# Field-pair scoring tower in raw Bass: ordering of the embedding preparation list, depth of the product and partial-sum buffers with their waits, and a marker in the gather loop

A Trainium2 kernel in raw Bass, reviewed for correctness before it was run.

## The reference

~~~python
import numpy as np
import jax
import jax.numpy as jnp
def _softmax(x, axis=-1):
    return jax.nn.softmax(x, axis=axis)
def _gelu(x):
    return jax.nn.gelu(x, approximate=True)
def _silu(x):
    return jax.nn.silu(x)
def _sigmoid(x):
    return jax.nn.sigmoid(x)
def _layernorm(x, axis=-1, eps=1e-05):
    m = jnp.mean(x, axis=axis, keepdims=True)
    v = jnp.var(x, axis=axis, keepdims=True)
    return (x - m) / jnp.sqrt(v + eps)
def _scatter_add(tgt, idx, src, axis=0):
    return tgt.at[idx].add(src)
def _segment_sum(src, seg, n):
    return jax.ops.segment_sum(src, seg, n)
kernel_name = 'mk_dlrm_tower_d1_rec_r8_9e22c7'
def setup_inputs(seed: int=0):
    np.random.seed(seed)
    _w = jnp.asarray
    def _rec_inputs():
        import jax
        import jax.numpy as jnp
        _tk = jax.random.key(seed)
        dense_ctx = jax.random.normal(jax.random.fold_in(_tk, 190), (2048, 16), jnp.float32)
        ids = jnp.stack([jax.random.randint(jax.random.fold_in(_tk, 200 + f), (2048,), 0, v, jnp.int32) for f, v in enumerate([1250, 1250, 12500, 1250, 1250, 12500, 1000, 12500, 1250, 12500, 1250, 125000, 12500, 125000, 1250, 12500, 125000, 125000, 12500, 125000, 1250, 1250, 12500, 1000, 12500, 125000, 1000, 12500, 1250, 12500, 1000, 1250, 1000, 12500, 1000, 1000, 1250, 12500, 1250, 1000])], axis=1)
        tbl_0 = 0.05 * jax.random.normal(jax.random.fold_in(_tk, 500 + 0), (1250, 32), jnp.float32)
        tbl_1 = 0.05 * jax.random.normal(jax.random.fold_in(_tk, 500 + 1), (1250, 32), jnp.float32)
        tbl_2 = 0.05 * jax.random.normal(jax.random.fold_in(_tk, 500 + 2), (12500, 32), jnp.float32)
        tbl_3 = 0.05 * jax.random.normal(jax.random.fold_in(_tk, 500 + 3), (1250, 32), jnp.float32)
        tbl_4 = 0.05 * jax.random.normal(jax.random.fold_in(_tk, 500 + 4), (1250, 32), jnp.float32)
        tbl_5 = 0.05 * jax.random.normal(jax.random.fold_in(_tk, 500 + 5), (12500, 32), jnp.float32)
        tbl_6 = 0.05 * jax.random.normal(jax.random.fold_in(_tk, 500 + 6), (1000, 32), jnp.float32)
        tbl_7 = 0.05 * jax.random.normal(jax.random.fold_in(_tk, 500 + 7), (12500, 32), jnp.float32)
        tbl_8 = 0.05 * jax.random.normal(jax.random.fold_in(_tk, 500 + 8), (1250, 32), jnp.float32)
        tbl_9 = 0.05 * jax.random.normal(jax.random.fold_in(_tk, 500 + 9), (12500, 32), jnp.float32)
        tbl_10 = 0.05 * jax.random.normal(jax.random.fold_in(_tk, 500 + 10), (1250, 32), jnp.float32)
        tbl_11 = 0.05 * jax.random.normal(jax.random.fold_in(_tk, 500 + 11), (125000, 32), jnp.float32)
        tbl_12 = 0.05 * jax.random.normal(jax.random.fold_in(_tk, 500 + 12), (12500, 32), jnp.float32)
        tbl_13 = 0.05 * jax.random.normal(jax.random.fold_in(_tk, 500 + 13), (125000, 32), jnp.float32)
        tbl_14 = 0.05 * jax.random.normal(jax.random.fold_in(_tk, 500 + 14), (1250, 32), jnp.float32)
        tbl_15 = 0.05 * jax.random.normal(jax.random.fold_in(_tk, 500 + 15), (12500, 32), jnp.float32)
        tbl_16 = 0.05 * jax.random.normal(jax.random.fold_in(_tk, 500 + 16), (125000, 32), jnp.float32)
        tbl_17 = 0.05 * jax.random.normal(jax.random.fold_in(_tk, 500 + 17), (125000, 32), jnp.float32)
        tbl_18 = 0.05 * jax.random.normal(jax.random.fold_in(_tk, 500 + 18), (12500, 32), jnp.float32)
        tbl_19 = 0.05 * jax.random.normal(jax.random.fold_in(_tk, 500 + 19), (125000, 32), jnp.float32)
        tbl_20 = 0.05 * jax.random.normal(jax.random.fold_in(_tk, 500 + 20), (1250, 32), jnp.float32)
        tbl_21 = 0.05 * jax.random.normal(jax.random.fold_in(_tk, 500 + 21), (1250, 32), jnp.float32)
        tbl_22 = 0.05 * jax.random.normal(jax.random.fold_in(_tk, 500 + 22), (12500, 32), jnp.float32)
        tbl_23 = 0.05 * jax.random.normal(jax.random.fold_in(_tk, 500 + 23), (1000, 32), jnp.float32)
        tbl_24 = 0.05 * jax.random.normal(jax.random.fold_in(_tk, 500 + 24), (12500, 32), jnp.float32)
        tbl_25 = 0.05 * jax.random.normal(jax.random.fold_in(_tk, 500 + 25), (125000, 32), jnp.float32)
        tbl_26 = 0.05 * jax.random.normal(jax.random.fold_in(_tk, 500 + 26), (1000, 32), jnp.float32)
        tbl_27 = 0.05 * jax.random.normal(jax.random.fold_in(_tk, 500 + 27), (12500, 32), jnp.float32)
        tbl_28 = 0.05 * jax.random.normal(jax.random.fold_in(_tk, 500 + 28), (1250, 32), jnp.float32)
        tbl_29 = 0.05 * jax.random.normal(jax.random.fold_in(_tk, 500 + 29), (12500, 32), jnp.float32)
        tbl_30 = 0.05 * jax.random.normal(jax.random.fold_in(_tk, 500 + 30), (1000, 32), jnp.float32)
        tbl_31 = 0.05 * jax.random.normal(jax.random.fold_in(_tk, 500 + 31), (1250, 32), jnp.float32)
        tbl_32 = 0.05 * jax.random.normal(jax.random.fold_in(_tk, 500 + 32), (1000, 32), jnp.float32)
        tbl_33 = 0.05 * jax.random.normal(jax.random.fold_in(_tk, 500 + 33), (12500, 32), jnp.float32)
        tbl_34 = 0.05 * jax.random.normal(jax.random.fold_in(_tk, 500 + 34), (1000, 32), jnp.float32)
        tbl_35 = 0.05 * jax.random.normal(jax.random.fold_in(_tk, 500 + 35), (1000, 32), jnp.float32)
        tbl_36 = 0.05 * jax.random.normal(jax.random.fold_in(_tk, 500 + 36), (1250, 32), jnp.float32)
        tbl_37 = 0.05 * jax.random.normal(jax.random.fold_in(_tk, 500 + 37), (12500, 32), jnp.float32)
        tbl_38 = 0.05 * jax.random.normal(jax.random.fold_in(_tk, 500 + 38), (1250, 32), jnp.float32)
        tbl_39 = 0.05 * jax.random.normal(jax.random.fold_in(_tk, 500 + 39), (1000, 32), jnp.float32)
        _rk = jax.random.fold_in(_tk, 7)
        W_top1 = 0.0354441 * jax.random.normal(jax.random.fold_in(_tk, 801), (796, 512), jnp.float32)
        W_top2 = 0.0441942 * jax.random.normal(jax.random.fold_in(_tk, 802), (512, 256), jnp.float32)
        W_top3 = 0.0625 * jax.random.normal(jax.random.fold_in(_tk, 803), (256, 1), jnp.float32)
        b_top1 = jnp.zeros((512,), jnp.float32)
        b_top2 = jnp.zeros((256,), jnp.float32)
        return (dense_ctx, ids, tbl_0, tbl_1, tbl_2, tbl_3, tbl_4, tbl_5, tbl_6, tbl_7, tbl_8, tbl_9, tbl_10, tbl_11, tbl_12, tbl_13, tbl_14, tbl_15, tbl_16, tbl_17, tbl_18, tbl_19, tbl_20, tbl_21, tbl_22, tbl_23, tbl_24, tbl_25, tbl_26, tbl_27, tbl_28, tbl_29, tbl_30, tbl_31, tbl_32, tbl_33, tbl_34, tbl_35, tbl_36, tbl_37, tbl_38, tbl_39, W_top1, b_top1, W_top2, b_top2, W_top3)
    dense_ctx, ids, tbl_0, tbl_1, tbl_2, tbl_3, tbl_4, tbl_5, tbl_6, tbl_7, tbl_8, tbl_9, tbl_10, tbl_11, tbl_12, tbl_13, tbl_14, tbl_15, tbl_16, tbl_17, tbl_18, tbl_19, tbl_20, tbl_21, tbl_22, tbl_23, tbl_24, tbl_25, tbl_26, tbl_27, tbl_28, tbl_29, tbl_30, tbl_31, tbl_32, tbl_33, tbl_34, tbl_35, tbl_36, tbl_37, tbl_38, tbl_39, W_top1, b_top1, W_top2, b_top2, W_top3 = _rec_inputs()
    def _L0_rec_setup():
        import jax, jax.numpy as jnp
        import numpy as np
        NUM_FIELDS = 40
        _I_IDX, _J_IDX = np.triu_indices(NUM_FIELDS, k=1)
        key = jax.random.key(seed)
        k1, k2 = jax.random.split(key)
        batch, num_fields, embed_dim = (1024, NUM_FIELDS, 32)
        num_interactions = num_fields * (num_fields - 1) // 2
        embeddings = jax.random.normal(k1, (batch, num_fields, embed_dim), dtype=jnp.float32)
        W = jax.random.normal(k2, (num_interactions, embed_dim, embed_dim), dtype=jnp.float32)
        return {'embeddings': embeddings, 'W': W}
    _L0_rec_all = _L0_rec_setup()
    _L0_rec_in = {k: v for k, v in _L0_rec_all.items() if k in ('W',)}
    del _L0_rec_all
    return {'dense_ctx': dense_ctx, 'ids': ids, 'tbl_0': tbl_0, 'tbl_1': tbl_1, 'tbl_2': tbl_2, 'tbl_3': tbl_3, 'tbl_4': tbl_4, 'tbl_5': tbl_5, 'tbl_6': tbl_6, 'tbl_7': tbl_7, 'tbl_8': tbl_8, 'tbl_9': tbl_9, 'tbl_10': tbl_10, 'tbl_11': tbl_11, 'tbl_12': tbl_12, 'tbl_13': tbl_13, 'tbl_14': tbl_14, 'tbl_15': tbl_15, 'tbl_16': tbl_16, 'tbl_17': tbl_17, 'tbl_18': tbl_18, 'tbl_19': tbl_19, 'tbl_20': tbl_20, 'tbl_21': tbl_21, 'tbl_22': tbl_22, 'tbl_23': tbl_23, 'tbl_24': tbl_24, 'tbl_25': tbl_25, 'tbl_26': tbl_26, 'tbl_27': tbl_27, 'tbl_28': tbl_28, 'tbl_29': tbl_29, 'tbl_30': tbl_30, 'tbl_31': tbl_31, 'tbl_32': tbl_32, 'tbl_33': tbl_33, 'tbl_34': tbl_34, 'tbl_35': tbl_35, 'tbl_36': tbl_36, 'tbl_37': tbl_37, 'tbl_38': tbl_38, 'tbl_39': tbl_39, 'W_top1': W_top1, 'b_top1': b_top1, 'W_top2': W_top2, 'b_top2': b_top2, 'W_top3': W_top3, 'L0_rec_W': _L0_rec_in['W']}
def reference(dense_ctx, ids, tbl_0, tbl_1, tbl_2, tbl_3, tbl_4, tbl_5, tbl_6, tbl_7, tbl_8, tbl_9, tbl_10, tbl_11, tbl_12, tbl_13, tbl_14, tbl_15, tbl_16, tbl_17, tbl_18, tbl_19, tbl_20, tbl_21, tbl_22, tbl_23, tbl_24, tbl_25, tbl_26, tbl_27, tbl_28, tbl_29, tbl_30, tbl_31, tbl_32, tbl_33, tbl_34, tbl_35, tbl_36, tbl_37, tbl_38, tbl_39, W_top1, b_top1, W_top2, b_top2, W_top3, L0_rec_W):
    import jax
    import jax.numpy as jnp
    def _L0_rec_ref(embeddings, W):
        import jax, jax.numpy as jnp
        import numpy as np
        NUM_FIELDS = 40
        _I_IDX, _J_IDX = np.triu_indices(NUM_FIELDS, k=1)
        vi = embeddings[:, _I_IDX, :]
        vj = embeddings[:, _J_IDX, :]
        return jnp.einsum('bke,kef,bkf->bk', vi, W, vj)
    e = jnp.stack([tbl_0[ids[:, 0]], tbl_1[ids[:, 1]], tbl_2[ids[:, 2]], tbl_3[ids[:, 3]], tbl_4[ids[:, 4]], tbl_5[ids[:, 5]], tbl_6[ids[:, 6]], tbl_7[ids[:, 7]], tbl_8[ids[:, 8]], tbl_9[ids[:, 9]], tbl_10[ids[:, 10]], tbl_11[ids[:, 11]], tbl_12[ids[:, 12]], tbl_13[ids[:, 13]], tbl_14[ids[:, 14]], tbl_15[ids[:, 15]], tbl_16[ids[:, 16]], tbl_17[ids[:, 17]], tbl_18[ids[:, 18]], tbl_19[ids[:, 19]], tbl_20[ids[:, 20]], tbl_21[ids[:, 21]], tbl_22[ids[:, 22]], tbl_23[ids[:, 23]], tbl_24[ids[:, 24]], tbl_25[ids[:, 25]], tbl_26[ids[:, 26]], tbl_27[ids[:, 27]], tbl_28[ids[:, 28]], tbl_29[ids[:, 29]], tbl_30[ids[:, 30]], tbl_31[ids[:, 31]], tbl_32[ids[:, 32]], tbl_33[ids[:, 33]], tbl_34[ids[:, 34]], tbl_35[ids[:, 35]], tbl_36[ids[:, 36]], tbl_37[ids[:, 37]], tbl_38[ids[:, 38]], tbl_39[ids[:, 39]]], axis=1)
    z = _L0_rec_ref(e, L0_rec_W)
    z = z.reshape(z.shape[0], -1)
    h = jnp.concatenate([z, dense_ctx], axis=1)
    h = jnp.maximum(h @ W_top1 + b_top1, 0.0)
    h = jnp.maximum(h @ W_top2 + b_top2, 0.0)
    y = h @ W_top3
    return y
_drawn_inputs = setup_inputs
def setup_inputs(seed=0):
    import zlib
    import numpy as np
    out = dict(_drawn_inputs(seed))
    spreads = {'b_top1': (0.0, 0.1), 'b_top2': (0.0, 0.1)}
    factors = {}
    for name, (base, spread) in spreads.items():
        noise = np.random.default_rng([zlib.crc32(name.encode()), seed]).standard_normal(out[name].shape)
        drawn = base * np.exp(spread * noise) if base else spread * noise
        out[name] = jnp.asarray(drawn.astype(out[name].dtype))
    for name, factor in factors.items():
        out[name] = (out[name] * factor).astype(out[name].dtype)
    return out
~~~

## The kernel before

This version deadlocked:

~~~text
DeadlockException: Deadlock detected!
simulate(): machine quiescent with 14 timeline(s) still parked — deadlock:
  core 0 I-2859: parked on SemWait { wait: SyncWait { sync_type: semaphore, id: 115, ant_name: Some("v_transposed"), wait_mode: sem_ge_imm, wait_value: Some(2), wait_reg: None }, receive_overhead_ns: 8 }
  core 0 I-2861: parked on DeviceAcquire { device: Engine { engine: Activation, component: WAIT_STAGE }, role: OTHER, parts: DeviceParts { mask: 65535, mode: 0 } }
  core 0 I-3559: parked on SemWait { wait: SyncWait { sync_type: semaphore, id: 119, ant_name: Some("a_ready"), wait_mode: sem_ge_imm, wait_value: Some(2), wait_reg: None }, receive_overhead_ns: 7 }
  core 0 I-3561: parked on DeviceAcquire { device: Engine { engine: DVE, component: WAIT_STAGE }, role: OTHER, parts: DeviceParts { mask: 65535, mode: 0 } }
  core 0 I-3563: parked on DeviceAcquire { device: Engine { engine: DVE, component: WAIT_STAGE }, role: OTHER, parts: DeviceParts { mask: 65535, mode: 0 } }
  core 0 I-3565: parked on DeviceAcquire { device: Engine { engine: DVE, component: WAIT_STAGE }, role: OTHER, parts: DeviceParts { mask: 65535, mode: 0 } }
  core 0 I-3567: parked on DeviceAcquire { device: Engine { engine: DVE, component: WAIT_STAGE }, role: OTHER, parts: DeviceParts { mask: 65535, mode: 0 } }
  core 0 I-3569: parked on DeviceAcquire { device: Engine { engine: DVE, component: WAIT_STAGE }, role: OTHER, parts: DeviceParts { mask: 65535, mode: 0 } }
[cut]
~~~

~~~python
from contextlib import ExitStack
import concourse.bass as bass
from concourse import mybir
F32 = mybir.dt.float32
F32R = mybir.dt.float32r
I32 = mybir.dt.int32
ALU = mybir.AluOpType
ACT = mybir.ActivationFunctionType
P = 128
BATCH, FIELDS, EMB = 2048, 40, 32
DENSE = 16
H1, H2 = 512, 256
CHUNK = 256
TILES = CHUNK // P
CHUNKS = BATCH // CHUNK
GROUP = 8
GROUPS = FIELDS // GROUP
LO = P // GROUP
HI = EMB // LO
SOURCES = FIELDS // 2
ORDER = [1, 0] + list(range(2, SOURCES))
QUADS = [(n, m, t, 2 * m % GROUP == 0 and t == 2 * m // GROUP)
         for n, m in enumerate(ORDER) for t in range(2 * m // GROUP + 1)]
NQ = len(QUADS)
START = [min(q for q, x in enumerate(QUADS) if x[0] == n) for n in range(SOURCES)]
END = [max(q for q, x in enumerate(QUADS) if x[0] == n) for n in range(SOURCES)]
G_START = [START[GROUP // 2 * g] for g in range(GROUPS)]
G_LAST = [max(q for q, x in enumerate(QUADS) if x[2] == g) for g in range(GROUPS)]
BLOCKS = [(q, s, h) for q, x in enumerate(QUADS) for s in range(2) if s or not x[3] for h in range(HI)]
BLOCK_AT = {b: n for n, b in enumerate(BLOCKS)}
NB = len(BLOCKS)
PIECE = 8
PIECES = -(-NB // PIECE)
ZQ = P // GROUP
Z_TILES = -(-NQ // ZQ)
Z_END = [min(ZQ * (k + 1), NQ) for k in range(Z_TILES)]
DENSE_ROW = GROUP * (NQ % ZQ)
O1, O2 = H1 // P, H2 // P
LAG = 3
T1_AT = 3
T2_AT = 8
T3_AT = 17
assert NQ % 6 == 0 and DENSE_ROW % 32 == 0 and DENSE_ROW + DENSE <= P and DENSE_ROW
def field_prep():
    prep = []
    for n in range(SOURCES):
        back = START[n - 1] if n else START[-1] - NQ
        if n % (GROUP // 2) == 0:
            prep.append((START[n] - 3, "V", n // (GROUP // 2)))
            prep.append((START[n] - 2, "E", n))
        else:
            prep.append((max(back, START[n] - 3), "E", n))
    return prep
PREP = field_prep()
def prep_at(pos):
    for place, (p, kind, i) in enumerate(PREP):
        if p == pos:
            yield 0, kind, i, place
        if p + NQ == pos:
            yield 1, kind, i, place
def splits_at(pos):
    for g in range(GROUPS):
        if G_START[g] - 4 == pos:
            yield 0, g
        if G_START[g] - 4 + NQ == pos:
            yield 1, g
def pieces_at(pos):
    def upto(p):
        last = min(p + 4, NQ - 1)
        return BLOCK_AT[(last, 1, HI - 1)] // PIECE + 1
    return range(upto(pos - 1) if pos else 0, upto(pos))
def build(nc, ids, tables, w, dense, w1, b1, w2, b2, w3, ident, staircase, out):
    with ExitStack() as ctx:
        def sb(name, shape, dt=F32):
            return ctx.enter_context(nc.sbuf_tensor(name, shape, dt))
        def psum(name, shape):
            return ctx.enter_context(nc.psum_tensor(name, shape, F32))
        def sem(name):
            return ctx.enter_context(nc.semaphore(name))
        w_sb = sb("w_sb", [P, NB, P])
        stage = sb("stage", [P, 2, PIECE * P])
        ids_all = sb("ids_all", [P, CHUNKS * TILES * FIELDS], I32)
        ids_now = sb("ids_now", [P, TILES, FIELDS], I32)
        raw = sb("raw", [P, TILES, FIELDS, EMB])
        hl = sb("hl", [P, 2, TILES, GROUP, 2, EMB])
        et = sb("et", [P, 2, 2, CHUNK])
        v = sb("v", [P, GROUPS, HI, CHUNK])
        prod = sb("prod", [P, 2, 2, HI, CHUNK])
        s_sb = sb("s_sb", [P, 3, 2, CHUNK])
        zt = sb("zt", [P, 2, 2, CHUNK])
        w1_sb = sb("w1_sb", [P, Z_TILES, 2, H1])
        w2_sb = sb("w2_sb", [P, O1, H2])
        w3_sb = sb("w3_sb", [P, O2])
        b1_sb = sb("b1_sb", [P, O1])
        b2_sb = sb("b2_sb", [P, O2])
        h1_sb = sb("h1_sb", [P, O1, CHUNK])
        h2_sb = sb("h2_sb", [P, O2, CHUNK])
        y_sb = sb("y_sb", [1, CHUNK])
        id_sb = sb("id_sb", [P, P])
        stair = sb("stair", [P, 2 * P - GROUP])
        a_ps = psum("a_ps", [P, 2, 2, HI, CHUNK])
        z_ps = psum("z_ps", [P, 2, CHUNK])
        t_ps = psum("t_ps", [P, 2, CHUNK])
        h_ps = psum("h_ps", [P, O1, CHUNK])
        const_in = sem("const_in")
        ids_in = sem("ids_in")
        top_in = sem("top_in")
        w_in = [sem(f"w_in{i}") for i in range(2)]
        ids_copied = sem("ids_copied")
        gathered = [sem(f"gathered{g}") for g in range(GROUPS)]
        w_rounded = sem("w_rounded")
        w_ready = sem("w_ready")
        h_split = sem("h_split")
        l_split = sem("l_split")
        v_transposed = sem("v_transposed")
        e_transposed = sem("e_transposed")
        v_ready = sem("v_ready")
        e_ready = sem("e_ready")
        a_ready = sem("a_ready")
        multiplied = sem("multiplied")
        s_ready = sem("s_ready")
        summed = sem("summed")
        z_ready = sem("z_ready")
        dense_in = sem("dense_in")
        top1_done = sem("top1_done")
        h1_ready = sem("h1_ready")
        top2_done = sem("top2_done")
        h2_ready = sem("h2_ready")
        top3_done = sem("top3_done")
        y_ready = sem("y_ready")
        y_out = sem("y_out")
        def chunks(eng, body, tail):
            body(0, True, False)
            with eng.Fori(1, CHUNKS - 1) as c:
                body(c, False, False)
            body(CHUNKS - 1, False, True)
            tail(CHUNKS)
        block = ctx.enter_context(nc.Block())
        @block.sync
        def _(sp):
            sp.dma_start(ids_all[:], ids).then_inc(ids_in, 16)
            for p in range(PIECES):
                if p >= 2:
                    sp.wait_ge(w_ready, p - 1)
                n = min(PIECE, NB - p * PIECE) * P
                for copy in range(4):
                    sp.dma_start(stage[32 * copy:32 * copy + 32, p % 2, 0:n],
                                 w[:, p * PIECE * P:p * PIECE * P + n]).then_inc(w_in[p % 2], 16)
            def dense_of(c):
                sp.wait_ge(top1_done, c * Z_TILES + 2)
                sp.dma_start(zt[DENSE_ROW:DENSE_ROW + DENSE, 1, 0, :],
                             dense[:, bass.ds(c * CHUNK, CHUNK)]).then_inc(dense_in, 16)
            def result_of(c):
                sp.wait_ge(y_ready, c + 1)
                sp.dma_start(out[:, bass.ds(c * CHUNK, CHUNK)], y_sb[:]).then_inc(y_out, 16)
            dense_of(0)
            with sp.Fori(1, CHUNKS) as c:
                result_of(c - 1)
                dense_of(c)
            result_of(CHUNKS - 1)
            sp.wait_ge(y_out, 16 * CHUNKS)
        @block.gpsimd
        def _(pool):
            def body(c, first):
                if not first:
                    for g in range(GROUPS):
                        pool.wait_ge(gathered[g], 16 * TILES * GROUP * c)
                nc.gpsimd.tensor_copy(ids_now[:].rearrange("p t f -> p (t f)"),
                                      ids_all[:, bass.ds(c * TILES * FIELDS, TILES * FIELDS)]).then_inc(ids_copied, 1)
                pool.wait_ge(ids_copied, c + 1)
                for g in range(GROUPS):
                    if not first:
                        pool.wait_ge(l_split, GROUPS * (c - 1) + g + 1)
                        pool.wait_ge(v_transposed, GROUPS * (c - 1) + g + 1)
                    for t in range(TILES):
                        for f in range(GROUP * g, GROUP * g + GROUP):
                            pool.indirect_dma_start(
                                out=raw[:, t, f, :], out_offset=None, in_=tables[f],
                                in_offset=bass.IndirectOffsetOnAxis(ap=ids_now[:, t, f:f + 1], axis=0),
                            ).then_inc(gathered[g], 16)
            pool.wait_ge(ids_in, 16)
            body(0, True)
            with pool.Fori(1, CHUNKS) as c:
                body(c, False)
        @block.tensor
        def _(pe):
            mm = nc.tensor.matmul
            def transposes(c, kind, i, place, first):
                if not (first and place == 0):
                    k = PREP[place - 1][1]
                    idx = PREP[place - 1][2]
                    cc = c if place else c - 1
                    if k == "V":
                        pe.wait_ge(v_ready, GROUPS * cc + idx + 1)
                    else:
                        pe.wait_ge(e_ready, SOURCES * cc + idx + 1)
                if kind == "V":
                    pe.wait_ge(gathered[i], 16 * TILES * GROUP * (c + 1))
                    for h in range(HI):
                        for t in range(TILES):
                            fields = raw[:, t, GROUP * i:GROUP * i + GROUP, :].rearrange("p f e -> p (f e)")
                            last = nc.tensor.transpose(
                                t_ps[:, h, P * t:P * t + P],
                                fields[:, h::HI], id_sb[:])
                    last.then_inc(v_transposed, 1)
                else:
                    g = ORDER[i] * 2 // GROUP
                    pe.wait_ge(l_split, GROUPS * c + g + 1)
                    j = 2 * ORDER[i] % GROUP
                    for t in range(TILES):
                        pair = hl[:, g % 2, t, j:j + 2].rearrange("p j s e -> p (j s e)")
                        last = nc.tensor.transpose(t_ps[:, 0, P * t:P * t + P], pair, id_sb[:])
                    last.then_inc(e_transposed, 1)
            def a_of(c, q, first):
                n, m, t, half = QUADS[q]
                if not (first and q < 2):
                    pe.wait_ge(multiplied, NQ * c + q - 1)
                if q == START[n]:
                    pe.wait_ge(e_ready, SOURCES * c + n + 1)
                if first:
                    pe.wait_ge(w_ready, BLOCK_AT[(q, 1, HI - 1)] // PIECE + 1)
                for s in range(half, 2):
                    for h in range(HI):
                        last = mm(a_ps[:, q % 2, s, h, :],
                                  w_sb[:, BLOCK_AT[(q, s, h)], :].bitcast(F32R),
                                  et[:, n % 2, s, :].bitcast(F32R), start=True, stop=True)
                last.then_inc(a_ready, 1)
            def sum_of(c, q, first):
                half = int(QUADS[q][3])
                pe.wait_ge(s_ready, NQ * c + q + 1)
                k = q // ZQ
                if q % ZQ == 0 and not (first and k == 0):
                    pe.wait_ge(z_ready, Z_TILES * c + k)
                at = P - GROUP - GROUP * (q % ZQ)
                mm(z_ps[:, half:2, :], stair[:, at:at + P], s_sb[:, q % 3, half:2, :],
                   start=q % ZQ == 0, stop=q + 1 == Z_END[k], skip_group_check=True).then_inc(summed, 1)
            def top1(c, k, unit, first):
                s, o = divmod(unit, O1)
                if unit == 0:
                    pe.wait_ge(z_ready, Z_TILES * c + k + 1)
                    if k == 0:
                        if first:
                            pe.wait_ge(top_in, 16 * 5)
                        else:
                            pe.wait_ge(y_ready, c)
                    if k == Z_TILES - 1:
                        pe.wait_ge(dense_in, 16 * (c + 1))
                rows = P if k < Z_TILES - 1 else DENSE_ROW if s else DENSE_ROW + DENSE
                last = mm(h_ps[:, o, :], w1_sb[0:rows, k, s, P * o:P * o + P], zt[0:rows, k % 2, s, :],
                          start=k == 0 and s == 0 and o % 2 == 0, stop=k == Z_TILES - 1 and s == 1,
                          skip_group_check=True)
                if unit == 2 * O1 - 1:
                    last.then_inc(top1_done, 1)
            def top2(c, unit):
                o, k = divmod(unit, O1)
                if unit == 0:
                    pe.wait_ge(h1_ready, O1 * (c + 1))
                last = mm(h_ps[:, o, :], w2_sb[:, k, P * o:P * o + P], h1_sb[:, k, :],
                          start=k == 0, stop=k == O1 - 1)
                if k == O1 - 1:
                    last.then_inc(top2_done, 1)
            def top3(c):
                pe.wait_ge(h2_ready, O2 * (c + 1))
                for k in range(O2):
                    last = mm(h_ps[0:1, 2, :], w3_sb[:, k:k + 1], h2_sb[:, k, :], start=k == 0, stop=k == O2 - 1)
                last.then_inc(top3_done, 1)
            def rest(c, pos, first):
                if pos < LAG:
                    sum_of(c - 1, NQ + pos - LAG, False)
                for unit in range(2 * O1):
                    if pos == T1_AT + unit // 2:
                        top1(c - 1, Z_TILES - 1, unit, False)
                if T2_AT <= pos < T2_AT + O1 * O2:
                    top2(c - 1, pos - T2_AT)
                if pos == T3_AT:
                    top3(c - 1)
            def body(c, first, final):
                if first:
                    for p, kind, i in PREP:
                        if p < 0:
                            transposes(0, kind, i, PREP.index((p, kind, i)), True)
                for pos in range(NQ):
                    for ahead, kind, i, place in prep_at(pos):
                        if not (ahead and final):
                            transposes(c + ahead, kind, i, place, False)
                    a_of(c, pos, first)
                    if not first:
                        rest(c, pos, first)
                    if pos >= LAG:
                        sum_of(c, pos - LAG, first)
                    for k in range(Z_TILES - 1):
                        unit = pos - (Z_END[k] + T1_AT)
                        if 0 <= unit < 2 * O1:
                            top1(c, k, unit, first)
            def tail(c):
                for pos in range(T3_AT + 1):
                    rest(c, pos, False)
            pe.wait_ge(const_in, 32)
            chunks(pe, body, tail)
        @block.scalar
        def _(act):
            copy = nc.scalar.activation
            def split_hi(c, g, first):
                act.wait_ge(gathered[g], 16 * TILES * GROUP * (c + 1))
                n = GROUP // 2 * (g - 1) if g >= 2 else 0
                if g >= 2:
                    act.wait_ge(e_transposed, SOURCES * c + n)
                elif not first:
                    act.wait_ge(e_transposed, SOURCES * c if g == 0 else SOURCES * c - GROUP // 2)
                copy(hl[:, g % 2, :, :, 0, :].bitcast(F32R), raw[:, :, GROUP * g:GROUP * g + GROUP, :],
                     ACT.Copy).then_inc(h_split, 1)
            def evacuate(c, kind, i, first):
                if kind == "V":
                    act.wait_ge(v_transposed, GROUPS * c + i + 1)
                    if not first:
                        act.wait_ge(multiplied, NQ * (c - 1) + G_LAST[i] + 1)
                    copy(v[:, i], t_ps[:], ACT.Copy).then_inc(v_ready, 1)
                else:
                    act.wait_ge(e_transposed, SOURCES * c + i + 1)
                    if i >= 2:
                        act.wait_ge(a_ready, NQ * c + END[i - 2] + 1)
                    elif not first:
                        act.wait_ge(a_ready, NQ * (c - 1) + END[SOURCES + i - 2] + 1)
                    for s in range(2):
                        for half in range(2):
                            last = copy(et[64 * half:64 * half + 64, i % 2, s, :].bitcast(F32R),
                                        t_ps[64 * s:64 * s + 64, 0, :], ACT.Copy)
                    last.then_inc(e_ready, 1)
            def z_of(c, k, first):
                act.wait_ge(summed, NQ * c + Z_END[k])
                if not (first and k < 2):
                    act.wait_ge(top1_done, Z_TILES * c + k - 1)
                rows = P if k < Z_TILES - 1 else DENSE_ROW
                copy(zt[0:rows, k % 2], z_ps[0:rows], ACT.Copy).then_inc(z_ready, 1)
            def rest(c, pos):
                if pos == LAG - 1:
                    z_of(c - 1, Z_TILES - 1, False)
                if pos == T2_AT - 1:
                    act.wait_ge(top1_done, Z_TILES * c)
                    for o in range(O1):
                        copy(h1_sb[:, o, :], h_ps[:, o, :], ACT.Relu, bias=b1_sb[:, o:o + 1]).then_inc(h1_ready, 1)
                if pos == T3_AT - 1:
                    act.wait_ge(top2_done, O2 * c)
                    for o in range(O2):
                        copy(h2_sb[:, o, :], h_ps[:, o, :], ACT.Relu, bias=b2_sb[:, o:o + 1]).then_inc(h2_ready, 1)
                if pos == T3_AT:
                    act.wait_ge(top3_done, c)
                    result(c)
            def result(c):
                if not isinstance(c, int) or c > 1:
                    act.wait_ge(y_out, 16 * (c - 1))
                copy(y_sb[:], h_ps[0:1, 2, :], ACT.Copy).then_inc(y_ready, 1)
            def body(c, first, final):
                if first:
                    split_hi(0, 0, True)
                    for p, kind, i in PREP:
                        if p < 0:
                            evacuate(0, kind, i, True)
                for pos in range(NQ):
                    if first:
                        for p in pieces_at(pos):
                            act.wait_ge(w_in[p % 2], 64 * (p // 2 + 1))
                            n = min(PIECE, NB - p * PIECE)
                            copy(w_sb[:, PIECE * p:PIECE * p + n, :].bitcast(F32R),
                                 stage[:, p % 2, 0:n * P].rearrange("p (n c) -> p n c", c=P),
                                 ACT.Copy).then_inc(w_rounded, 1)
                    for ahead, g in splits_at(pos):
                        if not (ahead and final):
                            split_hi(c + ahead, g, first and not ahead)
                    for ahead, kind, i, _ in prep_at(pos):
                        if not (ahead and final):
                            evacuate(c + ahead, kind, i, first and not ahead)
                    if not first:
                        rest(c, pos)
                    for k in range(Z_TILES - 1):
                        if pos == Z_END[k] - 1 + LAG:
                            z_of(c, k, first)
            def tail(c):
                for pos in range(T3_AT + 1):
                    rest(c, pos)
            act.dma_start(id_sb[:], ident).then_inc(const_in, 16)
            act.dma_start(stair[:], staircase).then_inc(const_in, 16)
            act.dma_start(b1_sb[:], b1).then_inc(top_in, 16)
            act.dma_start(b2_sb[:], b2).then_inc(top_in, 16)
            act.dma_start(w3_sb[:], w3).then_inc(top_in, 16)
            act.dma_start(w2_sb[:], w2).then_inc(top_in, 16)
            act.dma_start(w1_sb[:], w1).then_inc(top_in, 16)
            chunks(act, body, tail)
        @block.vector
        def _(dve):
            tt = nc.vector.tensor_tensor
            def split_lo(c, g):
                dve.wait_ge(h_split, GROUPS * c + g + 1)
                tt(hl[:, g % 2, :, :, 1, :].bitcast(F32R), raw[:, :, GROUP * g:GROUP * g + GROUP, :],
                   hl[:, g % 2, :, :, 0, :], ALU.subtract).then_inc(l_split, 1)
            def multiply(c, q):
                n, m, t, half = QUADS[q]
                dve.wait_ge(a_ready, NQ * c + q + 1)
                if q == min(i for i, x in enumerate(QUADS) if x[2] == t):
                    dve.wait_ge(v_ready, GROUPS * c + t + 1)
                k = 2 - half
                tt(prod[:, q % 2, half:2].rearrange("p s h b -> p s (h b)"),
                   a_ps[:, q % 2, half:2].rearrange("p s h b -> p s (h b)"),
                   v[:, t].rearrange("p h b -> p (h b)").unsqueeze(1).broadcast_to([P, k, HI * CHUNK]),
                   ALU.mult).then_inc(multiplied, 1)
            def add(c, q, first):
                half = int(QUADS[q][3])
                dve.wait_ge(multiplied, NQ * c + q + 1)
                if not (first and q < 3):
                    dve.wait_ge(summed, NQ * c + q - 2)
                tt(s_sb[:, q % 3, half:2], prod[:, q % 2, half:2, 0, :], prod[:, q % 2, half:2, 1, :],
                   ALU.add).then_inc(s_ready, 1)
            def body(c, first, final):
                if first:
                    split_lo(0, 0)
                for pos in range(NQ):
                    if first:
                        for p in pieces_at(pos):
                            dve.wait_ge(w_rounded, p + 1)
                            n = min(PIECE, NB - p * PIECE)
                            lo = w_sb[P // 2:P, PIECE * p:PIECE * p + n, :]
                            tt(lo.bitcast(F32R),
                               stage[P // 2:P, p % 2, 0:n * P].rearrange("p (n c) -> p n c", c=P),
                               lo, ALU.subtract).then_inc(w_ready, 1)
                    for ahead, g in splits_at(pos):
                        if not (ahead and final):
                            split_lo(c + ahead, g)
                    multiply(c, pos)
                    if pos:
                        add(c, pos - 1, first)
                    elif not first:
                        add(c - 1, NQ - 1, False)
            def tail(c):
                add(c - 1, NQ - 1, False)
            chunks(dve, body, tail)
def kernel(**inputs):
    import numpy as np
    import concourse.bacc as bacc
    from concourse.bass_utils import run_bass_kernel_spmd
    nc = bacc.Bacc("TRN2", target_bir_lowering=False, num_devices=1)
    arrays = {}
    def given(name, a):
        arrays[name] = np.ascontiguousarray(a)
        return nc.dram_tensor(name, a.shape, mybir.dt.from_np(a.dtype), kind="ExternalInput").ap()
    i_of, j_of = np.triu_indices(FIELDS, k=1)
    pair = -np.ones((FIELDS, FIELDS), np.int64)
    pair[i_of, j_of] = np.arange(len(i_of))
    ids = np.asarray(inputs["ids"]).reshape(CHUNKS * TILES, P, FIELDS).transpose(1, 0, 2).reshape(P, -1)
    w_in = np.asarray(inputs["L0_rec_W"])
    w = np.zeros((EMB, NB, GROUP, LO), w_in.dtype)
    w1_in = np.asarray(inputs["W_top1"])
    w1 = np.zeros((P, Z_TILES, 2, H1), w1_in.dtype)
    for (q, s, h), n in BLOCK_AT.items():
        _, m, t, _ = QUADS[q]
        for u in range(GROUP):
            k = pair[GROUP * t + u, 2 * m + s] if GROUP * t + u < 2 * m + s else -1
            if k >= 0:
                w[:, n, u, :] = w_in[k, h::HI, :].T
                w1[GROUP * (q % ZQ) + u, q // ZQ, s] = w1_in[k]
    w1[DENSE_ROW:DENSE_ROW + DENSE, Z_TILES - 1, 0] = w1_in[len(i_of):]
    stair = np.zeros((P, 2 * P - GROUP), np.float32)
    stair[np.arange(P), P - GROUP + np.arange(P) // LO] = 1
    args = [
        given("ids_d", ids),
        [given(f"tbl_{f}_d", np.asarray(inputs[f"tbl_{f}"])) for f in range(FIELDS)],
        given("w_d", w.reshape(EMB, -1)),
        given("dense_d", np.asarray(inputs["dense_ctx"]).T),
        given("w_top1_d", w1),
        given("b_top1_d", np.asarray(inputs["b_top1"]).reshape(O1, P).T),
        given("w_top2_d", np.asarray(inputs["W_top2"]).reshape(O1, P, H2).transpose(1, 0, 2)),
        given("b_top2_d", np.asarray(inputs["b_top2"]).reshape(O2, P).T),
        given("w_top3_d", np.asarray(inputs["W_top3"]).reshape(O2, P).T),
        given("ident_d", np.eye(P, dtype=np.float32)),
        given("stair_d", stair),
    ]
    y = nc.dram_tensor("y_d", (1, BATCH), F32, kind="ExternalOutput").ap()
    build(nc, *args, y)
    r = run_bass_kernel_spmd(nc, [arrays], core_ids=[0])
    return r.results[0]["y_d"].reshape(BATCH, 1)
~~~

## The change

The kernel gathers 40 embedding rows per sample, scores all field pairs through per-pair matrices in split F32R precision, and feeds the scores plus dense features to a three-layer tower, eight chunks of 256 samples at a time. This version sorts the preparation list by position, so that each use of the shared transpose bank waits for the use that actually precedes it. The product buffer becomes three deep with an explicit wait on `s_ready` before reuse, and the partial-sum buffer shrinks to two slots to stay within SBUF. The gather loop also gets a sequencer increment between its waits and its DMAs.

~~~diff
--- before.py
+++ after.py
@@ -49,9 +49,9 @@
             prep.append((START[n] - 3, "V", n // (GROUP // 2)))
             prep.append((START[n] - 2, "E", n))
         else:
             prep.append((max(back, START[n] - 3), "E", n))
-    return prep
+    return sorted(prep, key=lambda x: x[0])
 PREP = field_prep()
 def prep_at(pos):
     for place, (p, kind, i) in enumerate(PREP):
         if p == pos:
@@ -84,10 +84,10 @@
         raw = sb("raw", [P, TILES, FIELDS, EMB])
         hl = sb("hl", [P, 2, TILES, GROUP, 2, EMB])
         et = sb("et", [P, 2, 2, CHUNK])
         v = sb("v", [P, GROUPS, HI, CHUNK])
-        prod = sb("prod", [P, 2, 2, HI, CHUNK])
-        s_sb = sb("s_sb", [P, 3, 2, CHUNK])
+        prod = sb("prod", [P, 3, 2, HI, CHUNK])
+        s_sb = sb("s_sb", [P, 2, 2, CHUNK])
         zt = sb("zt", [P, 2, 2, CHUNK])
         w1_sb = sb("w1_sb", [P, Z_TILES, 2, H1])
         w2_sb = sb("w2_sb", [P, O1, H2])
         w3_sb = sb("w3_sb", [P, O2])
@@ -106,8 +106,9 @@
         ids_in = sem("ids_in")
         top_in = sem("top_in")
         w_in = [sem(f"w_in{i}") for i in range(2)]
         ids_copied = sem("ids_copied")
+        rows_free = sem("rows_free")
         gathered = [sem(f"gathered{g}") for g in range(GROUPS)]
         w_rounded = sem("w_rounded")
         w_ready = sem("w_ready")
         h_split = sem("h_split")
@@ -171,8 +172,9 @@
                 for g in range(GROUPS):
                     if not first:
                         pool.wait_ge(l_split, GROUPS * (c - 1) + g + 1)
                         pool.wait_ge(v_transposed, GROUPS * (c - 1) + g + 1)
+                    pool.sem_inc(rows_free, 1)
                     for t in range(TILES):
                         for f in range(GROUP * g, GROUP * g + GROUP):
                             pool.indirect_dma_start(
                                 out=raw[:, t, f, :], out_offset=None, in_=tables[f],
@@ -231,9 +233,9 @@
                 k = q // ZQ
                 if q % ZQ == 0 and not (first and k == 0):
                     pe.wait_ge(z_ready, Z_TILES * c + k)
                 at = P - GROUP - GROUP * (q % ZQ)
-                mm(z_ps[:, half:2, :], stair[:, at:at + P], s_sb[:, q % 3, half:2, :],
+                mm(z_ps[:, half:2, :], stair[:, at:at + P], s_sb[:, q % 2, half:2, :],
                    start=q % ZQ == 0, stop=q + 1 == Z_END[k], skip_group_check=True).then_inc(summed, 1)
             def top1(c, k, unit, first):
                 s, o = divmod(unit, O1)
                 if unit == 0:
@@ -392,24 +394,26 @@
             def split_lo(c, g):
                 dve.wait_ge(h_split, GROUPS * c + g + 1)
                 tt(hl[:, g % 2, :, :, 1, :].bitcast(F32R), raw[:, :, GROUP * g:GROUP * g + GROUP, :],
                    hl[:, g % 2, :, :, 0, :], ALU.subtract).then_inc(l_split, 1)
-            def multiply(c, q):
+            def multiply(c, q, first):
                 n, m, t, half = QUADS[q]
+                if not (first and q < 3):
+                    dve.wait_ge(s_ready, NQ * c + q - 2)
                 dve.wait_ge(a_ready, NQ * c + q + 1)
                 if q == min(i for i, x in enumerate(QUADS) if x[2] == t):
                     dve.wait_ge(v_ready, GROUPS * c + t + 1)
                 k = 2 - half
-                tt(prod[:, q % 2, half:2].rearrange("p s h b -> p s (h b)"),
+                tt(prod[:, q % 3, half:2].rearrange("p s h b -> p s (h b)"),
                    a_ps[:, q % 2, half:2].rearrange("p s h b -> p s (h b)"),
                    v[:, t].rearrange("p h b -> p (h b)").unsqueeze(1).broadcast_to([P, k, HI * CHUNK]),
                    ALU.mult).then_inc(multiplied, 1)
             def add(c, q, first):
                 half = int(QUADS[q][3])
                 dve.wait_ge(multiplied, NQ * c + q + 1)
-                if not (first and q < 3):
-                    dve.wait_ge(summed, NQ * c + q - 2)
-                tt(s_sb[:, q % 3, half:2], prod[:, q % 2, half:2, 0, :], prod[:, q % 2, half:2, 1, :],
+                if not (first and q < 2):
+                    dve.wait_ge(summed, NQ * c + q - 1)
+                tt(s_sb[:, q % 2, half:2], prod[:, q % 3, half:2, 0, :], prod[:, q % 3, half:2, 1, :],
                    ALU.add).then_inc(s_ready, 1)
             def body(c, first, final):
                 if first:
                     split_lo(0, 0)
@@ -424,9 +428,9 @@
                                lo, ALU.subtract).then_inc(w_ready, 1)
                     for ahead, g in splits_at(pos):
                         if not (ahead and final):
                             split_lo(c + ahead, g)
-                    multiply(c, pos)
+                    multiply(c, pos, first)
                     if pos:
                         add(c, pos - 1, first)
                     elif not first:
                         add(c - 1, NQ - 1, False)
~~~

## The check

The check is the build for the chip, then a run in the instruction-level simulator with its race detector on. The run must end, and the outputs must be finite and agree with the reference within bounds. The ways it can end:

A. it passes
B. a data race: two accesses to the same memory (SBUF, PSUM or DRAM) that nothing orders, a PSUM bank conflict among them
C. a semaphore race: a wait that different increments can meet, or an increment or clear that is not ordered with a wait and can change what the wait sees
D. deadlock or hang: instructions wait on each other for ever, whether the build finds the cycle, the simulator stops, or the run times out
E. NaN or inf turns up in an output or on the way
F. wrong values: finite, but they differ from the reference by more than the check allows
G. a read of memory that was never written or still holds another tile's data, or an access out of bounds
H. the build refuses the kernel: no space, an operand or instruction that the hardware rules do not allow, or a check of the builder such as low-precision accumulation
I. the chip stops the program with an error

## The review, before the run

Constants: NQ=60, NB=230, Z_END=[16,32,48,60], DENSE_ROW=96. START runs 0,1,2,3,4,6,8,10,12,15…55.

**The old stall.** Unsorted, `V1` (position 1) stood after `E3` (position 2). PE therefore waited at position 1 for an evacuation that comes later. Sorted, the list reads V0,E0,E1,E2,V1,E3,E4,E5…, which is issue order on both PE and ACT. The sort is stable and keeps the E and V indices increasing, so the counts `SOURCES * cc + idx + 1` and `GROUPS * cc + idx + 1` still match.

**E evacuations against `a_ready`.** The tightest is E4 at position 2, which needs END[2]=2. PE issues `a_of(2)` right after the E4 transposes in that position, without waiting for E4. E5 at 4 needs 3, E9 at 12 needs 11, and next-chunk E0 at 58 needs 54. No cycle.

**prod.** `multiply(q)` waits `s_ready >= NQ*c+q-2`, so adds through q-3 are done, which is the last reader of slot q%3. DVE has already issued add(q-2) by then. 60%3=0 keeps the slots aligned across chunks.

**s_sb.** `add(q)` waits `summed >= NQ*c+q-1`, so sums through q-2 are done, the last reader of slot q%2. PE runs sum(q-2) at position q+1, after `a_of(q+1)`, whose wait on `multiplied` needs only multiply(q-1). DVE reaches add(q) after multiply(q+1). No cycle. At a chunk edge, add(c-1,59) needs sum 57, which PE issues at position 0.

**hl and raw.** `split_hi` waits for the transposes of the group two earlier; g=0 waits for 20c and g=1 for 20c-4. Pool waits for `l_split` and `v_transposed` before refilling raw, and the ACT read is covered through `h_split`.

**et and v.** et reuse waits on `a_ready`. v reuse waits on `multiplied` at G_LAST = 55..59.

**PSUM.** a_ps takes 4 banks, z_ps 1, t_ps 1 and h_ps 2: all 8.
- The two a_ps slots lie in separate bank pairs, and slot reuse waits on `multiplied`.
- z_ps restarts only after `z_ready`.
- In h_ps, `o % 2 == 0` starts each bank once and the odd column half overwrites on cleared bits. The PSUM page of the Trainium skill gives this as a valid idiom for disjoint columns.
- top2, top3 and the next top1 wait on `h1_ready`, `h2_ready` and `y_ready`.

**zt.** The dense DMA into rows 96..111 of slot 1 waits `top1_done >= 4c+2`, after tile 1 was read. The next write of those rows, z_of(c+1,1), waits for 4c+4. Tile 3 copies only rows 0..95.

**DMA semaphores.** `gathered[g]` is waited at 256(c+1), the full total of 16 DMAs, and no refill starts before its waiters pass. `w_in` waits at multiples of 64, and SP holds back by `w_ready`. `top_in` is 80 and `const_in` is 32. ACT reads the biases behind `top1_done`, which follows PE's `top_in` wait.

**`rows_free`.** Nothing waits on it, so it can neither block nor be met early. It depends only on `sem_inc` being accepted by the builder.

**Space.** The tensors sum to 211,264 bytes per partition against about 208 KiB (224 KiB less 16 KiB scratch, as the SBUF page states). That fits with about 1.5 KB left; a three-slot s_sb would have needed 213,312.

**Values.** The h::HI split matches `w_in[k, h::HI, :].T`. The staircase sends partition p to row 8(q%16)+p//16. The half quads (1,5,14,27,44) never start a z tile, and their unused w1 rows are zero. The hi/lo split covers all four products.

**Drain.** The tails run positions 0..17 and finish sums 57..59, top1, top2, top3 and the last add.

**Least trust:** Pool's refill of raw inside the loop. Many DMAs follow two waits, and the earlier version stalled before PE, ACT or DVE reached a second chunk. The SBUF margin comes next.

A 0.70, B 0.11, C 0.03, D 0.05, E 0.01, F 0.03, G 0.01, H 0.05, I 0.01

Forecast: A

## The result

The version passed the check.

## Why

**The transpose bank and the sorted list.** `t_ps` fills one bank, and each use must wait until ACT has emptied the previous one. `transposes` finds that use by `PREP[place - 1]`, so list order has to equal issue order.

Unsorted, the list ran E2 (position 1), E3 (position 2), V1 (position 1), E4 (position 2). In PE's stream the code order is: E2 and V1 at position 1, then `a_of` for quad 1, then E3 at position 2. V1's list predecessor was E3, so PE at position 1 waited for `e_ready >= 4`. That count needs E3's transposes, which stand later in the same PE stream.

The earlier message fits this. ACT is parked on `v_transposed` at 2, which is the second V block. DVE is parked on `a_ready` at 2, which is quad 1.

`return sorted(prep, key=lambda x: x[0])` puts V1 behind E2. The sort is stable, so within a position the issue order is kept. No other V block was out of order: V2, V3 and V4 stand at 9, 21 and 37, and their predecessors at 8, 18 and 33.

The unsorted list held a second fault behind the first. E3 would have waited only for E2, and could have overwritten V1's transposes before ACT read them. This comes from the code and was not run.

**`prod`, three slots.** `multiply(q)` rewrites the slot that `add(q-3)` read. `dve.wait_ge(s_ready, NQ * c + q - 2)` covers the adds through q-3, and those stand earlier in DVE's stream. A count of `NQ * c + q` would have needed `add(q-1)`, which DVE issues after `multiply(q)`, so DVE would have waited for itself. The older two-slot code had no such wait; its run stopped before showing whether the race detector objects.

**`s_sb`, two slots.** `add(q)` rewrites what the sum of q-2 read. `dve.wait_ge(summed, NQ * c + q - 1)` covers the sums through q-2. Leaving the old `q - 2` beside the new `q % 2` would have let DVE overwrite a slot that PE might still be reading. PE issues sum q-2 at position q+1, after `a_of(q+1)`, whose wait on `multiplied` reaches no further than `multiply(q-1)`, so that wait closes no cycle with `add(q)`.

**Chunk edges.** `assert NQ % 6 == 0` keeps both `q % 2` and `q % 3` aligned from one chunk to the next. At q = 0 of chunk c the `s_ready` wait is 60c-2, which is the previous chunk's adds through 57, the last reader of slot 0.

**Space.** The tensors add up to 211,264 bytes per partition. Three slots in both `prod` and `s_sb` would come to 213,312, above the about 212,800 left for the tensors. That refusal was not run.

**Refill of `raw`.** Pool waits on `l_split` and `v_transposed` for the group before it gathers again. DVE's subtract follows ACT's copy through `h_split`, and `v_transposed` counts PE's V transposes, so all three readers of the old rows are covered.

**Not settled.** Nothing waits on `rows_free`. This version without `pool.sem_inc(rows_free, 1)` is not shown, so whether the pass depends on it is open. The separate effects of the sort, the `prod` wait and the slot swap are likewise not shown by runs.

## On a chip

Nothing shown ran on a chip. The Trainium skill's VectorE page says consecutive Vector instructions do not make a read-after-write safe without a semaphore; the code has those waits on `multiplied` and, for slot reuse, on `s_ready`, but their effect on silicon, and the precision of the F32R split there, are untested here.

## The review in hindsight

The forecast of A was right. The step that decided it was writing out the sorted list (V0,E0,E1,E2,V1,E3,E4,…) and checking it against issue order, then testing the tightest evacuation, E4 at position 2, against `a_of(2)`. The two slot changes were closed in the same way, with the count and the last reader named for each.

One explanation was thin. The review says PE "waited at position 1 for an evacuation that comes later". The stronger fact is that E3's transposes themselves come later in PE's own stream, which makes the stall certain. It also did not notice that the unsorted list left E3 without a wait on V1's evacuation.

For `rows_free` it showed that the increment is harmless, but gave no reason for its presence; the code gives none either. Its least-trusted place, the refill of `raw`, held in the run; the waits it cited are in the code, but whether `rows_free` between them and the DMAs also mattered is open.

## What to carry to other kernels

When a wait is derived from the previous entry of a schedule list, check that list order equals the order in which the engine issues the entries; one entry out of place can make an engine wait for its own later instruction. When a buffer's slot count changes, recompute the index, the wait count and the first-trip exemption together, and name the last reader of the slot. Then check that the wait is met by work that does not itself depend on the waiting instruction, and that at loop edges either the slot count divides the trip length or the wait there covers the slot's actual last reader.
